# A change to a kernel

A Trainium2 kernel in Tile. Each change is traced through the code before it is run; then its result is given, and at the end why.

## The inputs

From the reference program:

~~~python
kernel_name = 'mk_xattn_ffn_d2_seqx_r4_45d20b'
~~~

The reference program's inputs, by name, type and shape:

~~~text
x: float32 [8, 512, 256]
ctx_512: float32 [8, 512, 128]
L0_xattn_Wk: float32 [256, 256]
L0_xattn_bk: float32 [256]
L0_xattn_Wq: float32 [256, 256]
L0_xattn_bq: float32 [256]
L0_xattn_Wv: float32 [256, 256]
L0_xattn_bv: float32 [256]
L0_xattn_Wck: float32 [128, 256]
L0_xattn_bck: float32 [256]
L0_xattn_Wcq: float32 [256, 256]
L0_xattn_bcq: float32 [256]
L0_xattn_Wcv: float32 [128, 256]
L0_xattn_bcv: float32 [256]
L0_xattn_Wp: float32 [256, 256]
L0_xattn_bp: float32 [256]
L0_ffn_w1: float32 [1024, 256]
L0_ffn_b1: float32 [1024]
L0_ffn_w2: float32 [256, 1024]
L0_ffn_b2: float32 [256]
L1_xattn_Wq: float32 [256, 256]
L1_xattn_bq: float32 [256]
L1_xattn_Wk: float32 [128, 256]
L1_xattn_bk: float32 [256]
L1_xattn_Wv: float32 [128, 256]
L1_xattn_bv: float32 [256]
L1_xattn_Wo: float32 [256, 256]
L1_xattn_bo: float32 [256]
L1_ffn_w1: float32 [1024, 256]
L1_ffn_b1: float32 [1024]
L1_ffn_w2: float32 [256, 1024]
L1_ffn_b2: float32 [256]
~~~

## The kernel

This version passes the check below. Parts that the changes do not touch are left out, as marked.

~~~python
import heapq
from contextlib import ExitStack
import concourse.bass as bass
from concourse import mybir
from concourse.masks import make_identity
F32 = mybir.dt.float32
F32R = mybir.dt.float32r
BF16 = mybir.dt.bfloat16
SYNC = mybir.DependencyInfo(mybir.DependencyClass.Sync, mybir.DependencyReason.DATA)
AF = mybir.ActivationFunctionType
ALU = mybir.AluOpType
AX = mybir.AxisListType
DRAM = bass.MemoryType.DRAM
NB, T, C, CC, H, D, FF = 8, 512, 256, 128, 16, 16, 1024
P = 128
NT = T // P
MAGIC = 12582912.0
NEG = -1e30
LN_EPS = 1e-5
VST = 20
NQK = 3
LEAD = 4.0
NEARLY = 5
TURNED = 3
FT = 2
BUFS = {
    "p": 14, "xa": 1, "xlt": 2, "cxt": 2, "qkt": 2, "ev": 2, "oc": 2, "rb": 1, "ys": 2, "yt": 1, "xb": 2,
    "fy": 1, "h": 1, "hq": 1, "hqt": 1, "xr": 1, "xqt": 2, "mx": 2, "vt": 2,
}
UNITS = (
    [(k, b) for b in range(6) for k in "SC"]
    + [("X", 0)]
    + [u for b in range(6, 8) for u in (("S", b), ("C", b), ("X", b - 5))]
    + [("X", b) for b in range(3, 8)]
)
NU = len(UNITS)
NG = 4 * NU
MAXS = {"X": [(p, (qt,)) for qt in range(NT) for p in (1, 0)]}
MAXS["S"] = [(p, qts) for qts in ((0, 2), (1,), (3,)) for p in (1, 0)]
EXPS = {"X": [(p, (kt,)) for kt in range(NT) for p in (0, 1)]}
EXPS["S"] = [(p, kts) for kts in ((0,), (1, 3), (2,)) for p in (0, 1)]
AVS = {"X": [(0,), (1,), (2,), (3,)], "S": [(0,), (1,), (2,), (3,)]}
for of in (MAXS, EXPS, AVS):
    of["C"] = of["X"]
MAX_STEPS, EXP_STEPS, AV_STEPS = (
    [(G, i) for G in range(NG) for i in range(len(of[UNITS[G // 4][0]]))] for of in (MAXS, EXPS, AVS)
)
CAPS = {"sm": 2, "st": 2, "av": 2, "gn": 3}
LAT = 0.06
PE_OUT = 0.2
SWITCH = 0.095
RATE = {
    "act": (0.171, 1 / 1202), "dve": (0.16, 1 / 962), "dve2": (0.16, 1 / 1500),
    "pool": (0.19, 1 / 1200), "pool2": (0.184, 1 / 471),
}
OVERLAP = {"act": 0.1, "dve": 0.085, "pool": 0.035}
class Plan:
    def __init__(self):
        self.clock = dict.fromkeys(("pe", "act", "dve", "pool", "sp", "dma"), 0.0)
        self.at = {}
        self.jobs = []
        self.rings = {tag: [0.0] * n for tag, n in BUFS.items()}
        self.free = dict.fromkeys(range(8), 0.0)
        self.caps = dict(CAPS)
        self.held = {use: [] for use in CAPS}
        self.turn = 0.0
        self.mode = "full"
    @property
    def now(self):
        return self.clock["pe"]
    def run(self, eng, us, *deps):
        t = max(self.clock[eng], self.now, *(d + LAT for d in deps)) + us
        self.clock[eng] = t - OVERLAP.get(eng, 0.0)
        return t
    def pe(self, cols, mode="full"):
        if mode != self.mode:
            self.clock["pe"] += SWITCH
            self.mode = mode
        self.clock["pe"] += 0.008 + cols / 2340
        return self.clock["pe"] + PE_OUT - LAT
    def would(self, kind, n, *deps):
        fixed, rate = RATE[kind]
        return max(self.clock[kind], self.now, *(d + LAT for d in deps)) + fixed + n * rate
    def op(self, kind, n, *deps):
        fixed, rate = RATE[kind]
        return self.run(kind.rstrip("2"), fixed + n * rate, *deps)
    def dma(self, kb, *deps, dims=2, rate=195):
        t = self.run("sp", 0.33 if dims == 2 else 0.65, *deps)
        self.clock["dma"] = max(self.clock["dma"], t + 0.95) + kb / rate
        return self.clock["dma"] + 0.35
    def until(self, *keys):
        while not all(k in self.at for k in keys):
            yield self.now + 0.2
        t = max((self.at[k] for k in keys), default=0.0)
        if t + LAT > self.now:
            yield t + LAT
        return t
    def take(self, tag):
        ring = self.rings[tag]
        while not ring:
            yield self.now + 0.2
        t = heapq.heappop(ring)
        if t + LAT > self.now:
            yield t + LAT
        return t
    def give(self, tag, t):
        heapq.heappush(self.rings[tag], t)
    def _best(self, use, n=1):
        if not self.caps[use]:
            return None
        now = self.now
        free = {i: max(t, now) for i, t in self.free.items()}
        if use == "sm":
            can = [(max(t, free[i + 1]), i) for i, t in free.items() if i % 2 == 0 and i + 1 in free]
            if not can:
                return None
            t, i = min(can)
            got = [i, i + 1]
        else:
            can = sorted((t, free.get(i ^ 1, 1e9) <= now, i) for i, t in free.items())
            if len(can) < n:
                return None
            got = [i for _, _, i in can[:n]]
            t = can[n - 1][0]
        held = self.held[use] = sorted(x for x in self.held[use] if x > now)
        k = len(held) - self.caps[use]
        if t <= now:
            t = max(self.free[i] for i in got)
        return max(t, held[k] if k >= 0 else 0.0), got
    def bank_at(self, use, n=1):
        best = self._best(use, n)
        return best and best[0]
    def bank_take(self, use, n=1):
        got = self._best(use, n)[1]
        self.caps[use] -= 1
        for i in got:
            del self.free[i]
        return got[0] if n == 1 else got
    def bank_give(self, use, i, t, last=True):
        if last:
            self.caps[use] += 1
            self.held[use].append(t)
        self.free[i] = t
        if use == "sm":
            self.free[i + 1] = t
    def start(self, job, prio=1):
        self.jobs.append([self.now, 0.0, prio, job])
    def run_jobs(self, before=None):
        while True:
            ready = [
                j for j in self.jobs if j[0] <= self.now and (not j[1] or before is None or j[0] < before)
            ]
            if not ready:
                return False
            j = min(ready, key=lambda j: (j[1] > 0, j[2], j[0]))
            was = self.now
            r = next(j[3], None)
            if r is None:
                self.jobs.remove(j)
            elif isinstance(r, tuple):
                j[0], j[1] = r[0], r[1]
            else:
                j[0], j[1] = r, 0.0
            if self.now > was:
                return True
FEED = {"rows": 2.2, "cols": 1.4, "full": 1.4}
PATIENCE = {"rows": 0.0, "cols": 3.0, "full": -3.0}
GQ, AHEAD = 4, 3
H1, H2 = {}, {}
DVE_HANDICAP = 0.3
class Readers:
    def __init__(self, eng, of, last):
        self.eng, self.of, self.last = eng, of, last
    def __getattr__(self, name):
        f = getattr(self.eng, name)
        def call(*args, **kw):
            r = f(*args, **kw)
            for a in (*args, *kw.values()):
                for i in self.of.get(a.tensor.name, ()) if isinstance(a, bass.AP) else ():
                    self.last[i][1].append(r.ins)
            return r
        return call
class Writer(Readers):
    def __init__(self, tc, *args):
        super().__init__(tc.nc.tensor, *args)
        self.tc = tc
    def matmul(self, out, *args, **kw):
        r = self.eng.matmul(out, *args, **kw)
        name = out.tensor.name
        for i in self.of[name]:
            if self.last[i][0] != name:
                for reader in self.last[i][1]:
                    self.tc.add_manual_dep(r.ins, reader.name, SYNC, reason="bank")
                self.last[i] = (name, [])
        return r
class Engines:
    def __init__(self, tc):
        nc = tc.nc
        with ExitStack() as guards:
            self.banks = [guards.enter_context(nc.psum_tensor(f"bank{i}", (P, T), F32)).ap() for i in range(8)]
        self.pairs = [
            nc.alloc_psum_tensor(f"pair{i}", (P, 2 * T), F32).ap().rearrange("p (a b) -> p a b", a=2) for i in range(4)
        ]
        of = {f"bank{i}": (i,) for i in range(8)}
        of.update({f"pair{i}": (2 * i, 2 * i + 1) for i in range(4)})
        last = [("", []) for _ in range(8)]
        self.tensor = Writer(tc, of, last)
        self.vector, self.scalar = (Readers(e, of, last) for e in (nc.vector, nc.scalar))
        self.gpsimd, self.sync = nc.gpsimd, nc.sync
def build(tc, A, out):
    nc = Engines(tc)
    ctx = ExitStack()
    ctx.enter_context(tc.manual_schedule())
    const = ctx.enter_context(tc.tile_pool(name="const", bufs=1))
    dram = ctx.enter_context(tc.tile_pool(name="dram", bufs=1, space=DRAM))
    work_stack, ffn_stack = ExitStack(), ExitStack()
    wp = work_stack.enter_context(tc.tile_pool(name="work", bufs=1))
    ffp = ffn_stack.enter_context(tc.tile_pool(name="ffn0", bufs=1, side="right"))
    plan = Plan()
    at, take, give, until = plan.at, plan.take, plan.give, plan.until
    op, dma = plan.op, plan.dma
    def tile(tag, shape, dtype, name, pool=wp):
        return pool.tile(shape, dtype, tag=tag, name=name, bufs=BUFS[tag])
    pairs, banks = nc.pairs, nc.banks
    def gen_bank():
        while (t := plan.bank_at("gn")) is None:
            yield plan.now + 0.2
        i = plan.bank_take("gn")
        if t + LAT > plan.now:
            yield pe_next(t)
        return banks[i], i
    def give_bank(i, t):
        plan.bank_give("gn", i, t)
    def pe_next(t=None):
        return (plan.now if t is None else t + LAT, 1.0)
    with tc.tile_pool(name="start", bufs=1) as start:
        ident_f = start.tile([P, P], F32, name="ident_f")
        make_identity(tc.nc, ident_f)
        ident_r = const.tile([P, P], F32R, name="ident_r")
        nc.vector.tensor_copy(ident_r, ident_f)
    ident = ident_r.bitcast(F32)
    mhalf = const.tile([P, NT], F32, name="mhalf")
    nc.vector.memset(mhalf, -0.5)
    zero = const.tile([P, 1], F32, name="zero")
    nc.vector.memset(zero, 0.0)
    one = const.tile([P, 1], F32, name="one")
    nc.vector.memset(one, 1.0)
    ones_sq = one.broadcast_to([P, P])
    ident2 = const.tile([P, 2, P], BF16, name="ident2")
    mask2 = const.tile([P, 2, P], BF16, name="mask2")
    with tc.tile_pool(name="start_b", bufs=1) as start:
        ident_b = start.tile([P, P], BF16, name="ident_b")
        nc.vector.tensor_copy(ident_b, ident)
        mask_b = start.tile([P, P], BF16, name="mask_b")
# ... lines 255 to 258 left out
        for dst, of in ((ident2, ident_b), (mask2, mask_b)):
# ... lines 260 to 262 left out
    qk_bias = wp.tile([P, 6, 2], F32, name="qk_bias")
    qk_t = [wp.tile([P, 4, 2, T], F32R, name=f"qk{i}") for i in range(NQK)]
    v_t = [wp.tile([P, NT, H * VST + 12], F32, name=f"v{i}") for i in range(BUFS["vt"])]
    def copy_ts(dst, src):
        nc.gpsimd.tensor_scalar(dst, src, 1.0, 0.0, ALU.mult, ALU.add)
    def evacuate(dst, src, n, *deps, bias=None):
        if plan.would("act", n, *deps) <= plan.would("dve", n, *deps) + DVE_HANDICAP:
            if bias is None:
                nc.scalar.copy(dst, src)
                return op("act", n, *deps)
            nc.scalar.activation(dst, src, AF.Identity, bias=bias)
            return op("act", n + 110, *deps)
        if bias is None:
            nc.vector.tensor_copy(dst, src)
        else:
            nc.vector.tensor_scalar(dst, src, bias, None, ALU.add)
        return op("dve", n, *deps)
    def turn(dst, src):
        nc.sync.dma_start(dst, src, transpose=True)
        t = plan.run("sp", 1.29)
        plan.clock["dma"] = max(plan.clock["dma"], t + 0.95) + 0.8
        return plan.clock["dma"] + 0.4
    def low_part(dst, full, high):
        nc.gpsimd.tensor_tensor(dst, full, high.bitcast(F32), ALU.subtract)
    def unmagic(dst, src):
        nc.gpsimd.tensor_scalar(dst, src, -MAGIC, 1.0, ALU.add, ALU.mult)
    WSRC = {}
    for key, names in (
        ("wa", ["Sq0", "Sq1", "Sk0", "Sk1", "Cq0", "Cq1", "Xq0", "Xq1"]),
        ("wb", ["Ck0", "Ck1", "Xk0", "Xk1"]),
        ("wv", ["Vs", "Wp", "Wo"]),
        ("wc", ["Vc", "Vx"]),
    ):
        for i, nm in enumerate(names):
            WSRC[nm] = A[key][i]
    BIDX = {"Sq": 0, "Sk": 1, "Cq": 2, "Ck": 3, "Xq": 4, "Xk": 5}
    WT = {nm: wp.tile([P, 2, 1 if nm in ("Ck", "Xk") else 2, P], F32, name=f"w_{nm}") for nm in BIDX}
    for nm in ("Vs", "Wp", "Wo", "Vc", "Vx"):
        WT[nm] = wp.tile([P, 1 if nm in ("Vc", "Vx") else 2, C], F32, name=f"w_{nm}")
    def weights_job():
        b6 = A["qk_bias"].rearrange("(g c d h) i u -> g c h d (i u)", g=2, c=2, h=2)
        for n, nm in enumerate(("Sq", "Sk", "Cq", "Ck", "Xq", "Xk")):
            for u in range(2):
                nk = WT[nm].shape[2]
                yield from take("oc")
                raw = tile("oc", [P, T], F32, f"raw_{nm}{u}")[:, : nk * P]
                nc.sync.dma_start(raw, WSRC[f"{nm}{u}"])
                t = dma(64 * nk)
                if n == 0 and u == 0:
                    for c, g, h in ((c, g, h) for c in range(2) for g in range(2) for h in range(2)):
                        p0 = 64 * c + 2 * g + h
# ... lines 314 to 316 left out
                for k in range(nk):
                    for h in range(2):
                        full = raw[:, k * P : (k + 1) * P].rearrange("p (g c d h) -> p h c d g", g=2, c=2, h=2)
                        dst = WT[nm][:, u, k].rearrange("p (c d g h) -> p h c d g", c=2, g=2, h=2)
                        (nc.vector if n < 2 else nc.gpsimd).tensor_copy(dst[:, h], full[:, h])
                        t = plan.run("dve" if n < 2 else "pool", 0.2)
                give("oc", t)
                at["w", nm, u] = t
            if n == 1:
                for v in ("Vs", "Vc", "Vx", "Wp", "Wo"):
                    nc.sync.dma_start(WT[v].rearrange("p k m -> p (k m)"), WSRC[v])
                    at["w", v] = dma(256)
    xlt, uses = {}, {}
    def used(key, tag, t):
        uses[key][0] -= 1
        uses[key][1] = max(uses[key][1], t)
        if not uses[key][0]:
            give(tag, uses[key][1])
    def stats(x, nm):
        st = wp.tile([P, NT, 6], F32, tag="bnst", name=f"st_{nm}", bufs=3)
        mv = wp.tile([P, NT, 2], F32, tag="bnmv", name=f"mv_{nm}", bufs=3)
        r = wp.tile([P, NT], F32, tag="rstd", name=f"r_{nm}", bufs=3)
        neg = wp.tile([P, NT], F32, tag="nmean", name=f"nm_{nm}", bufs=3)
# ... lines 340 to 351 left out
    def normalise(dst, src, nm, r, t):
        nc.gpsimd.tensor_scalar(dst, src, nm[:, t : t + 1], 1.0, ALU.add, ALU.mult)
        nc.gpsimd.tensor_scalar(dst, dst, r[:, t : t + 1], 0.0, ALU.mult, ALU.add)
        return plan.run("pool", 0.95)
# ... lines 356 to 359 left out
        x = tile("xa", [P, NT, C], F32, f"xa_{nm}")
# ... lines 361 to 373 left out
        xlt[key] = tile("xlt", [P, 2, T], F32, f"xlt_{nm}")
# ... lines 375 to 386 left out
        at[key] = tm
    def ctx_job(key, b, nm):
        yield from take("cxt")
        xlt[key] = tile("cxt", [P, 1, T], F32, f"cxt_{nm}")
        uses[key] = [3, 0.0]
        nc.sync.dma_start(xlt[key][:, 0], A["ctxT"][b])
        at[key] = dma(256)
    KIND = {
# ... lines 395 to 398 left out
    def src_key(kind, b, which):
        return (("K", kind, b), "cxt") if which == "K" else ((which, b), "xlt")
    qkt_t = {}
    def prep_job(n):
        kind, b = UNITS[n // 2]
        u = n % 2
        yield from take("qkt")
        tt = tile("qkt", [P, 4, T], F32R, f"qkt{n}")
# ... lines 407 to 435 left out
        qkt_t[n] = (tt.bitcast(F32), tl)
        at["qkt", n] = max(tl[0], th)
    def stack_job(n):
        yield from until(("qkt", n))
        tf, tl = qkt_t.pop(n)
        if n >= NQK:
            yield from until(("exp", 2 * (n - NQK) + 1))
        dst = qk_t[n % NQK].bitcast(F32)
        for r, parts in enumerate((slice(0, 4, 3), slice(1, 4, 2), slice(0, 3, 2))):
            yield (at["qkt", n] if r < 2 else tl[1]) + LAT
            for c in range(2):
                nc.sync.dma_start(
# ... lines 448 to 450 left out
                t = dma(256, dims=3)
        at["stack", 2 * n] = at["stack", 2 * n + 1] = t
        give("qkt", t)
    VW = {"S": ("Vs", "S"), "C": ("Vc", "K"), "X": ("Vx", "K")}
    def vprep_job(un):
        kind, b = UNITS[un]
        nm, which = VW[kind]
        key, ring = src_key(kind, b, which)
        if un == 0:
            yield from until(("qkt", 1))
        yield from until(key, ("w", nm))
        xs = xlt[key]
        nk = xs.shape[1]
        yield from take("vt")
        for t0 in (0, 2):
# ... lines 466 to 476 left out
            give_bank(pb, t)
        used(key, ring, tm)
        at["v", un] = t
    mx_t = {}
    def masks(ps, c, blocks, lhs, rhs):
        n = len(range(*blocks.indices(NT)))
        diag = ps.rearrange("p (a b) -> p a b", b=P)[:, blocks]
        rows = slice(64 * c, 64 * c + 64)
        for k in range(2):
            nc.tensor.matmul(
                diag, lhs[rows, k], rhs[rows, k].unsqueeze(1).broadcast_to([64, n, P]), start=False, stop=k == 1
            )
    def max_ready(s):
        G, i = MAX_STEPS[s]
        t = plan.bank_at("sm")
        if ("stack", G) not in at or t is None or (i == 0 and G % 2 == 0 and not plan.rings["mx"]):
            return None
        return max(at["stack", G], t)
    def max_one(s):
        G, i = MAX_STEPS[s]
        kind, _ = UNITS[G // 4]
        p, qts = MAXS[kind][i]
        n = G // 2
        if i == 0 and G % 2 == 0:
            heapq.heappop(plan.rings["mx"])
            mx_t[n] = tile("mx", [P, 2, 4, NT], F32, f"mx{n}")
        pb = plan.bank_take("sm")
        ps = pairs[pb // 2]
        pair = 2 * (G % 2) + p
        size = [(qt + 1) * P if kind == "S" else T for qt in qts]
        offs = [sum(size[:x]) for x in range(len(qts))]
        for off, w, qt in zip(offs, size, qts):
            for c in range(2):
                q, k = (qk_t[n % NQK][64 * c : 64 * c + 48, pair, x] for x in range(2))
                nc.tensor.matmul(
                    ps[:, c, off : off + w], q[:, qt * P : (qt + 1) * P], k[:, :w],
                    start=off == 0, stop=kind != "S",
                )
        t = plan.pe(sum(size), mode="rows")
        if kind == "S":
            first = size[0] // P - 1
            step = size[-1] // P
            for c in range(2):
                masks(ps[:, c], c, slice(first, first + (len(qts) - 1) * step + 1, step), ident2, mask2)
            t = plan.pe(2 * len(qts) * P, mode="rows")
        for off, w, qt in zip(offs, size, qts):
            nc.vector.tensor_reduce(
                mx_t[n][:, :, pair, qt], ps[:, :, off : off + w], AX.X, ALU.max, negate=True
            )
            t = op("dve", 2 * w, t)
        plan.bank_give("sm", pb, t)
        if s + 1 == len(MAX_STEPS) or MAX_STEPS[s + 1][0] != G:
            at["max", G] = t
    def rows_job(n):
        yield from until(("max", 2 * n), ("max", 2 * n + 1))
        m = mx_t.pop(n).rearrange("p c g t -> p t c g")
        hl = wp.tile([P, NT, 2, 2, 4], F32R, tag="mhl", name=f"mhl{n}", bufs=1)
        nc.vector.tensor_copy(hl[:, :, :, 0], m)
# ... lines 535 to 539 left out
        for qt in range(NT):
            nc.tensor.matmul(
                ps[:16, qt * P : (qt + 1) * P], hl[:, qt].rearrange("p c a g -> p (c a g)"), ident_r,
                start=True, stop=True,
            )
        t = plan.pe(2 * T)
        row = wp.tile([16, T], F32R, tag="mrow", name=f"mrow{n}", bufs=1)
        t = evacuate(row, ps[:16], T, t)
        give_bank(pb, t)
        yield t + LAT
        for c in range(2):
            nc.sync.dma_start(
                qk_t[n % NQK].bitcast(F32)[64 * c + 48 : 64 * c + 50, :, 0], row.bitcast(F32)[8 * c : 8 * c + 8]
            )
            t = dma(16, dims=3)
        at["rows", 2 * n] = at["rows", 2 * n + 1] = t
    p_t, p_at, av_t, scr_o = {}, {}, {}, {}
    def exp_ready(s):
        G, _ = EXP_STEPS[s]
        t = plan.bank_at("st", 2)
        if ("rows", G) not in at or t is None or len(plan.rings["p"]) < 2:
            return None
        return max(at["rows", G], t)
    def exp_one(s):
        G, i = EXP_STEPS[s]
        kind, _ = UNITS[G // 4]
        p, kts = EXPS[kind][i]
        n = G // 2
        pair = 2 * (G % 2) + p
        pb = plan.bank_take("st", 2)
        tp = [heapq.heappop(plan.rings["p"]) for _ in range(2)]
        pt = [tile("p", [P, T], F32, f"p{G}_{i}_{c}") for c in range(2)]
        ps, off = [banks[x] for x in pb], 0
        for kt in kts:
            q0 = kt * P if kind == "S" else 0
            w = T - q0
            for c in range(2):
                q, k = (qk_t[n % NQK][64 * c : 64 * c + 50, pair, x] for x in range(2))
                nc.tensor.matmul(
                    ps[c][:, off : off + w], k[:, kt * P : (kt + 1) * P], q[:, q0:],
                    start=off == 0, stop=kind != "S",
                )
                p_t[G, kt, 2 * p + c] = pt[c][:, off : off + w]
            off += w
        t = plan.pe(off, mode="rows")
        if s + 1 == len(EXP_STEPS) or EXP_STEPS[s + 1][0] != G:
            at["exp", G] = t
        if kind == "S":
            step = (T - kts[0] * P) // P
            for c in range(2):
                masks(ps[c], c, slice(0, (len(kts) - 1) * step + 1, step), mask2, ident2)
            t = plan.pe(2 * len(kts) * P, mode="rows")
        tm = t
        for c in range(2):
            nc.scalar.activation(pt[c][:, :off], ps[c][:, :off], AF.Exp, scale=0.25)
            t = op("act", off, tm, tp[c])
            plan.bank_give("st", pb[c], t, c == 1)
        for kt in kts:
            p_at[G, kt, p] = t
    def av_ready(s):
        G, i = AV_STEPS[s]
        t = 0.0 if i else plan.bank_at("av")
        ps = [p_at.get((G, kt, p)) for kt in AVS[UNITS[G // 4][0]][i] for p in range(2)]
        if ("v", G // 4) not in at or None in ps or t is None:
            return None
        return max(*ps, at["v", G // 4], t)
    def av_part(s):
        G, i = AV_STEPS[s]
        un, g = G // 4, G % 4
        kind, _ = UNITS[un]
        kts = AVS[kind][i]
        if i == 0:
            av_t[G] = plan.bank_take("av")
        last = i == len(AVS[kind]) - 1
        for kt in kts:
            for j in range(4):
                h = 4 * g + j
                p = p_t.pop((G, kt, j))
                n = p.shape[-1]
                nc.tensor.matmul(
                    banks[av_t[G]][32 * j : 32 * j + 32, T - n :], v_t[un % 2][:, kt, h * VST : h * VST + 32],
                    p, start=kt == 0, stop=kt == kts[-1] and last,
                )
            t = plan.pe(4 * n + 30, mode="cols")
        for _ in range(2 * sum(ks[0] in kts for _, ks in EXPS[kind])):
            give("p", t)
        if last:
            at["av", G] = t
            if g == 3:
                give("vt", t)
    def evac_job(G):
        yield from until(("av", G))
        n = G // 2
        if G % 2 == 0:
            scr_o[n] = dram.tile([8, 32, T], F32, tag="scro", name=f"scro{n}", bufs=3)
        yield from take("ev")
        ev = tile("ev", [P, T], F32, f"ev{G}")
        i = av_t.pop(G)
        t = evacuate(ev, banks[i], T)
        plan.bank_give("av", i, t)
        yield t + LAT
        nc.sync.dma_start(scr_o[n][4 * (G % 2) : 4 * (G % 2) + 4].rearrange("h r n -> (h r) n"), ev)
        at["o", G] = dma(256)
        give("ev", at["o", G])
    y_t, ysum = {}, {}
    def post_job(n):
        kind, b = UNITS[n // 2]
        u = n % 2
        yield from until(("o", 2 * n + 1))
        zt = wp.tile([P, 32], F32, tag="z", name=f"z{n}", bufs=2)
        nc.sync.dma_start(zt, scr_o[n][:, D, :].rearrange("h (i e) -> h i e", e=32))
        t = dma(16, dims=3)
        yield from take("oc")
        o = tile("oc", [P, T], F32, f"oc{n}")
        nc.sync.dma_start(o, scr_o.pop(n)[:, :D, :])
        to = dma(256, dims=3)
        yield t + LAT
        r = wp.tile([P, 32], F32, tag="zr", name=f"zr{n}", bufs=2)
        nc.vector.reciprocal(r, zt)
        yield plan.run("dve", 0.27) + LAT
        d = dram.tile([8, T], F32, tag="scrz", name=f"scrz{n}", bufs=2)
        nc.sync.dma_start(d.rearrange("h (i e) -> h i e", e=32), r)
        yield dma(16) + LAT
        yield from take("rb")
        rb = tile("rb", [P, T], F32, f"rb{n}")
        nc.sync.dma_start(rb, d.unsqueeze(1).broadcast_to([8, D, T]))
        yield max(dma(256, dims=3), to) + LAT
        if kind == "S":
            yield from take("ys")
            y = ysum[b, u] = tile("ys", [P, T], F32, f"ys{n}")
            nc.gpsimd.tensor_tensor(y, o, rb, ALU.mult)
            t = op("pool2", T)
            give("rb", t)
            give("oc", t)
            at["ys", b, u] = t
            return
        if u == 0:
            yield from take("yt")
            y_t[kind, b] = tile("yt", [P, 2, T], F32, f"yt{n}")
        y = y_t[kind, b][:, u]
        nc.gpsimd.tensor_tensor(y, o, rb, ALU.mult)
        t = op("pool2", T)
        give("rb", t)
        give("oc", t)
        if kind == "C":
            nc.gpsimd.tensor_tensor(y, y, ysum.pop((b, u)), ALU.add)
            t = op("pool2", T)
            give("ys", t)
        at["y", kind, b, u] = t
    xb_t = {}
    def outproj_job(kind, b):
        key = ("0" if kind == "C" else "1", b)
        cvec = "c0" if kind == "C" else "c1"
        n = 2 * UNITS.index((kind, b))
        yield from until(("o", 2 * n + 1), cvec, *([("x3", b)] if kind == "X" else []))
        yield from take("xb")
        xb = xb_t[key] = tile("xb", [P, NT, C], F32, f"xb_{key[0]}{b}")
        nc.sync.dma_start(xb, A["x"][b] if kind == "C" else x3_d[b])
        yield dma(512) + LAT
        for t in range(NT):
            nc.gpsimd.tensor_tensor(xb[:, t], xb[:, t], W[cvec], ALU.add)
            yield op("pool2", C)
        nm = "Wp" if kind == "C" else "Wo"
        yield from until(("y", kind, b, 0), ("y", kind, b, 1), ("w", nm))
        yt = y_t.pop((kind, b))
        for t0 in (0, 2):
            ps, pb = yield from gen_bank()
            for t in (t0, t0 + 1):
                for k in range(2):
                    yield pe_next()
                    nc.tensor.matmul(
                        ps[:, (t - t0) * C : (t - t0 + 1) * C], yt[:, k, t * P : (t + 1) * P], WT[nm][:, k],
                        start=(k == 0), stop=(k == 1),
                    )
                    tm = plan.pe(4 * C)
            x = xb[:, t0 : t0 + 2, :]
            nc.vector.tensor_tensor(x, ps.rearrange("p (t c) -> p t c", t=2), x, ALU.add)
            t = op("dve", T, tm)
            give_bank(pb, t)
        give("yt", tm)
        at["x2" if kind == "C" else "x4", b] = t
    def last_heads_job():
        key = ("X", NB - 1)
        yield from until(("y", *key, 0))
        yt = y_t[key]
        yield from take("rb")
        ytok = tile("rb", [P, T], F32, "ytok").rearrange("p (t h d) -> p t h d", t=NT, d=D)
        for i, G in enumerate((NG - 2, NG - 1)):
            yield from take("oc")
            yield from until(("av", G))
            o = tile("oc", [P, T], F32, f"ol{i}")
            bank = av_t.pop(G)
            t = evacuate(o, banks[bank], T)
            plan.bank_give("av", bank, t)
            yield pe_next(t)
            ps, pb = yield from gen_bank()
            for k in range(NT):
                nc.tensor.matmul(ps[:, k * P : (k + 1) * P], o[:, k * P : (k + 1) * P], ident, start=True, stop=True)
            t = plan.pe(4 * T)
            give("oc", t)
            ps4 = ps.rearrange("p (t h r) -> p t h r", t=NT, h=4)
            rz = wp.tile([P, 32], F32, tag="zr", name=f"rz{i}", bufs=2)[:, :16].rearrange("p (t h) -> p t h", t=NT)
# ... lines 742 to 756 left out
    def last_proj_job():
# ... lines 758 to 760 left out
        xb = tile("xb", [P, NT, C], F32, f"xb_1{b}")
# ... lines 762 to 767 left out
        yt = y_t["X", b]
# ... lines 769 to 788 left out
        st = wp.tile([P, NT, 6], F32, tag="bnst", name="st_l", bufs=3)
        mv = wp.tile([P, NT, 2], F32, tag="bnmv", name="mv_l", bufs=3)
        rs = wp.tile([P, NT], F32, tag="rstd", name="r_l", bufs=3)
# ... lines 792 to 836 left out
    x2_d = dram.tile([NB, P, NT, C], F32, name="x2_d")
    x3_d = dram.tile([NB, P, NT, C], F32, name="x3_d")
    x4_d = dram.tile([NB, P, NT, C], F32, name="x4_d")
    y4_d = dram.tile([NB, P, NT, C], F32, name="y4_d")
    W = {}
    def row_bcast(name, n, pool):
        t = pool.tile([P, n], F32, name=f"bc_{name}")
        nc.sync.dma_start(t, A[name].broadcast_to([P, n]))
        return t
    def clip_recip(dst_inv, src, lo):
        nc.vector.tensor_scalar(src, src, lo, None, ALU.max)
        nc.vector.reciprocal(dst_inv, src)
    def small(n, tag, nm):
        return ffp.tile([P, n], F32, tag=tag, name=nm, bufs=2)
    def store_x2(b, x, t):
        yield t + LAT
        nc.sync.dma_start(x2_d[b], x)
        at["x2d", b] = dma(512)
        give("xb", at["x2d", b])
# ... lines 856 to 997 left out
    def ffn0_weights_job():
# ... lines 999 to 1001 left out
        for name, shape, ws in (("w1", [2, FF], "ws1"), ("w2", [8, C], "ws2")):
            W[name] = ffp.tile([P] + shape, BF16, name=f"l0{name}")
# ... lines 1004 to 1007 left out
            s = wp.tile([P, 4], F32, name=f"l0{name}s")
# ... lines 1009 to 1017 left out
            W[ws] = ffp.tile([P, 1], F32, name=f"l0{ws}")
            inv = ffp.tile([P, 1], F32, name=f"l0{ws}i")
# ... lines 1020 to 1033 left out
    w1q_d = dram.tile([P, 2, FF], BF16, name="w1q_d")
    w2q_d = dram.tile([P, 8, C], BF16, name="w2q_d")
    wsc = const.tile([P, 2], F32, name="wsc")
    amax4 = const.tile([P, NB + 1], F32, name="amax4")
    def all_max(ps, src, dst):
        nc.tensor.matmul(ps[:, :P], src.broadcast_to([P, P]), ident, start=True, stop=True)
        nc.vector.tensor_reduce(dst, ps[:, :P], AX.X, ALU.max)
    def ffn1_weights_job():
        yield from until("ffn0", ("exp", 20))
        for i, (name, shape, dst) in enumerate((("w1", [2, FF], w1q_d), ("w2", [8, C], w2q_d))):
# ... lines 1044 to 1047 left out
            s = wp.tile([P, 4], F32, name=f"l1{name}s")
# ... lines 1049 to 1058 left out
            inv = wp.tile([P, 1], F32, name=f"l1{name}i")
# ... lines 1060 to 1074 left out
    def cvec_job(name, wkey, vcols, brow, after):
# ... lines 1076 to 1080 left out
        vs = [wp.tile([P, 2], F32, name=f"cv{i}_{name}") for i in range(len(vcols))]
        for v, col in zip(vs, vcols):
            nc.sync.dma_start(v, A[col])
            dma(1)
        W[name] = row_bcast(brow, C, wp)
        yield dma(256) + LAT
        for v in vs[1:]:
# ... lines 1088 to 1097 left out
        at[name] = op("dve", C, t)
        give_bank(pb, at[name])
    def ln4_job(b):
        yield from until(("x4", b))
        x = xb_t.pop(("1", b))
        nc.sync.dma_start(x4_d[b], x)
        tx = dma(512)
# ... lines 1105 to 1108 left out
        for t in range(NT):
            te = normalise(y[:, t, :], x[:, t, :], neg, r, t)
        give("xb", max(te, tx))
        yield te + LAT
        nc.sync.dma_start(y4_d[b], y)
        te = dma(512)
        a = wp.tile([P, 2], F32, tag="a4", name=f"a4{b}", bufs=2)
        for t in range(0, NT, 2):
            nc.vector.tensor_reduce(
                a[:, t // 2 : t // 2 + 1], y[:, t : t + 2], AX.XY, ALU.max, apply_absolute_value=True
            )
            yield op("dve", 2 * C)
# ... lines 1121 to 1124 left out
    def init_job():
        yield from take("ev")
        ones = tile("ev", [4, T], F32, "ones_rows")
        nc.gpsimd.memset(ones, 1.0)
        t1 = plan.run("pool", 0.5)
        for i, t in enumerate(qk_t):
# ... lines 1131 to 1137 left out
            if i == 1:
                for v in v_t:
# ... lines 1140 to 1143 left out
                    plan.run("pool", 1.3)
        give("ev", te)
    def series(jobs):
        for j in jobs:
            yield from j
    def inputs_jobs():
        for kind, b in UNITS:
            if kind == "S":
                yield from ln_job(("S", b), lambda b=b: A["x"][b], f"s{b}", 7)
            else:
                yield from ctx_job(("K", kind, b), b, f"{kind}{b}")
            if kind == "X":
                yield from ln_job(("X", b), lambda b=b: x3_d[b], f"x{b}", 2)
    plan.start(series(rows_job(n) for n in range(2 * NU)), 0)
    plan.start(series(evac_job(G) for G in range(NG - 2)), 0)
# ... lines 1159 to 1161 left out
    plan.start(series(prep_job(n) for n in range(2 * NU)), 2)
    plan.start(series(stack_job(n) for n in range(2 * NU)), 0)
    plan.start(series(vprep_job(un) for un in range(NU)), 2)
    plan.start(series(post_job(n) for n in range(2 * NU - 1)), 1)
    plan.start(series(outproj_job(k, b) for k, b in UNITS[:-1] if k != "S"), 1)
    early = {"y4": {}}
    def early_job():
        yield from until("l1w")
        ffn_stack.close()
        pool = early["pool"] = ctx.enter_context(tc.tile_pool(name="early", bufs=1, side="right"))
        early["w1q"] = pool.tile([P, 2, FF], BF16, name="w1q")
        nc.sync.dma_start(early["w1q"], w1q_d)
        early["b1c"] = pool.tile([P, 8], F32, name="b1c")
        early["magic"] = pool.tile([P, 2], F32, name="magic")
# ... lines 1176 to 1179 left out
        for b in range(NEARLY):
            yield from until(("y4", b))
            early["y4"][b] = pool.tile([P, NT, C], F32, tag="y4", name=f"y4_{b}", bufs=NEARLY)
            nc.sync.dma_start(early["y4"][b], y4_d[b])
            dma(512)
    plan.start(series(ffn0_in_job(b) for b in range(NB)), 1)
    plan.start(series([ffn0_job(b) for b in range(NB)] + [early_job()]), 1)
    plan.start(series(ln4_job(b) for b in range(NB - 1)), 1)
    plan.start(cvec_job("c0", "wp_raw", ["l0_bv", "l0_bcv"], "l0_bp", ("exp", 0)), 4)
    plan.start(series([ffn0_weights_job(), ffn1_weights_job()]), 1)
    plan.start(last_heads_job(), 0)
    plan.start(last_proj_job(), 1)
    plan.start(turn_job(), 5)
    plan.start(cvec_job("c1", "wo_raw", ["l1_bv"], "l1_bo", ("exp", 20)), 4)
    def place(steps, s):
        if s == len(steps):
            return NG
        G, i = steps[s]
        return G + i / sum(g == G for g, _ in steps[max(0, s - 8) : s + 9])
    m_at = [place(MAX_STEPS, s) for s in range(len(MAX_STEPS) + 1)]
    e_at = [place(EXP_STEPS, s) for s in range(len(EXP_STEPS) + 1)]
    m = e = a = 0
    idle = 0
    while plan.jobs or a < len(AV_STEPS):
        ready = {
            "a": av_ready(a) if a < len(AV_STEPS) else None,
            "e": exp_ready(e) if e < len(EXP_STEPS) else None,
            "m": max_ready(m) if m < len(MAX_STEPS) else None,
        }
        can = {k: t is not None and t + LAT <= plan.now for k, t in ready.items()}
        before = plan.now
        ahead = m_at[m] - e_at[e]
        feed = {"m": plan.clock["dve"] - before, "e": plan.clock["act"] - before}
        can["m"] = can["m"] and ahead < LEAD
        urgent = [(feed[k], k) for k in "me" if can[k] and feed[k] < FEED[plan.mode]]
        if plan.run_jobs(0.0 if urgent else ready["a"] - PATIENCE[plan.mode] if can["a"] else None):
            idle = 0
            continue
        if any(can.values()):
            k = min(urgent)[1] if urgent else "a" if can["a"] else min((feed[k], k) for k in "me" if can[k])[1]
            if k == "a":
                av_part(a)
                a += 1
            elif k == "m":
                max_one(m)
                m += 1
            else:
                exp_one(e)
                e += 1
            idle = 0
        else:
            times = [t + LAT for t in ready.values() if t is not None] + [max(j[0], plan.now) for j in plan.jobs]
            plan.clock["pe"] = max(before + 1e-3, min(times, default=before))
            idle += 1
            assert idle < 20000, (m, e, a)
    work_stack.close()
    fp = ctx.enter_context(tc.tile_pool(name="tail", bufs=1))
    E = early["pool"]
    w1q, b1c = early["w1q"], early["b1c"]
    magic, unmag = early["magic"][:, 0:1], early["magic"][:, 1:2]
    w2q = fp.tile([P, 8, C], BF16, name="w2q")
    y4 = {}
    def batch_tile(b, what):
        pool, tag, bufs = (E, "y4", NEARLY) if b < NEARLY else (fp, "y4b", NB - NEARLY)
        return pool.tile([P, NT, C], F32, tag=tag, name=f"{what}_{b}", bufs=bufs)
    for b in range(NB):
        y4[b] = early["y4"].get(b)
        if y4[b] is None:
            y4[b] = batch_tile(b, "y4")
            nc.sync.dma_start(y4[b], y4_d[b])
    nc.sync.dma_start(w2q, w2q_d)
    b2r = row_bcast("l1_b2", C, fp)
    def scales(col, widx, nm):
        s = E.tile([P, 3], F32, name=f"sc_{nm}")
        all_max(banks[0], col, s[:, 0:1])
        nc.vector.tensor_scalar(s[:, 0:1], s[:, 0:1], 1e-6, 1.0 / 127.0, ALU.max, ALU.mult)
        nc.vector.reciprocal(s[:, 1:2], s[:, 0:1])
        nc.vector.tensor_tensor(s[:, 2:3], s[:, 0:1], wsc[:, widx : widx + 1], ALU.mult)
        return s
    am = E.tile([P, 2], F32, name="am")
# ... lines 1260 to 1262 left out
    g = fp.tile([P, 8, NB, T], F32, name="g")
    gmax = fp.tile([P, 2 * NB + 3], F32, name="gmax")
# ... lines 1265 to 1268 left out
    def quantise(b):
        y = y4[b]
        if b < TURNED:
            yq = yt_t[b] = E.tile([P, 2, T], BF16, tag="yt", name=f"tyt{b}", bufs=2)
# ... lines 1273 to 1277 left out
        else:
            yq = fp.tile([P, NT, C], BF16, tag="yq", name=f"tyq{b}", bufs=2)
            nc.gpsimd.tensor_scalar(y, y, sx[:, 1:2], MAGIC, ALU.mult, ALU.add)
            unmagic(yq, y)
            yt = E.tile([P, NT, 2, P], BF16, tag="yt", name=f"tyt{b}", bufs=2)
            turn(yt.rearrange("p t k n -> p (t k) n"), yq.rearrange("p t c -> p (t c)"))
            yt_t[b] = yt.rearrange("p t k n -> p k t n")
        x4[b] = batch_tile(b, "x4")
        nc.sync.dma_start(x4[b], x4_d[b])
    quantise(0)
    b1s = E.tile([P, 8], F32, name="b1s")
    nc.vector.tensor_scalar(b1s, b1c, sx[:, 2:3], None, ALU.mult)
    quantise(1)
    for b in range(NB):
        yt = yt_t[b]
        for f in range(8):
            ps = banks[2 + (8 * b + f) % 6]
            for k in range(2):
                nc.tensor.matmul(ps, w1q[:, k, f * P : (f + 1) * P], yt[:, k, :], start=(k == 0), stop=(k == 1))
            nc.scalar.activation(g[:, f, b, :], ps, AF.Gelu, scale=sx[:, 2:3], bias=b1s[:, f : f + 1])
            if f == 1 and b + 2 < NB:
                quantise(b + 2)
            for i, (bc, f0, f1) in enumerate(cuts):
                if (bc, f1) == (b, f + 1):
                    nc.vector.tensor_reduce(
                        gmax[:, i : i + 1], g[:, f0:f1, b, :], AX.XY, ALU.max, apply_absolute_value=True
                    )
    nc.vector.tensor_reduce(am[:, 1:2], gmax[:, : len(cuts)], AX.X, ALU.max)
    sg = scales(am[:, 1:2], 1, "g")
    b2s = fp.tile([P, C], F32, name="b2s")
    tail = Plan()
    KINDS = {"act": (0.28, 1 / 1200), "dve": (0.07, 1 / 1920), "pool": (0.24, 1 / 1200)}
    gq_t, gq_at = {}, {}
    def quickest(n, dep, handicap):
        end = {k: max(tail.clock[k], dep + LAT) + f + n * r + handicap.get(k, 0.0) for k, (f, r) in KINDS.items()}
        k = min(end, key=end.get)
        tail.clock[k] = end[k] - handicap.get(k, 0.0)
        return k, tail.clock[k]
    def quantise_g(i):
        b, t2 = i // 2, i % 2
        gq = gq_t[i] = fp.tile([P, 8, C], BF16, tag="gq", name=f"gq{i}", bufs=GQ)
        step = 4 if i == 0 else 8
        first = []
        for f in range(0, 8, step):
            gs = g[:, f : f + step, b, t2 * C : (t2 + 1) * C]
            k, t = quickest(step * C, 0.0, H1)
            if k == "act":
                nc.scalar.activation(gs, gs, AF.Identity, scale=sg[:, 1:2], bias=magic)
            elif k == "dve":
                nc.vector.tensor_scalar(gs, gs, sg[:, 1:2], MAGIC, ALU.mult, ALU.add)
            else:
                nc.gpsimd.tensor_scalar(gs, gs, sg[:, 1:2], MAGIC, ALU.mult, ALU.add)
            first.append((f, gs, t))
        for f, gs, t in first:
            dst = gq[:, f : f + step]
            k, t = quickest(step * C, t, H2)
            if k == "act":
                nc.scalar.activation(dst, gs, AF.Identity, bias=unmag)
            elif k == "dve":
# ... lines 1337 to 1340 left out
    def add_b2(b):
        for t in range(NT):
            nc.gpsimd.tensor_tensor(x4[b][:, t], x4[b][:, t], b2s, ALU.add)
            tail.clock["pool"] += 0.69
    for i in range(AHEAD):
        quantise_g(i)
    nc.vector.tensor_scalar(b2s, b2r, sg[:, 2:3], None, ALU.mult)
    add_b2(0)
    for i in range(2 * NB):
        b, t2 = i // 2, i % 2
        if i + AHEAD < 2 * NB:
            quantise_g(i + AHEAD)
        if t2 == 0 and b + 1 < NB:
            add_b2(b + 1)
        gq = gq_t.pop(i)
# ... lines 1356 to 1375 left out
    def wa(w):
        return [w[:, perm[u]].reshape(2, P, P).transpose(1, 0, 2).reshape(P, 2 * P) for u in range(2)]
    def wide(w, n):
        k = w.shape[0] // P
        return w.reshape(k, P, n).transpose(1, 0, 2)
# ... lines 1381 to 1408 left out
def kernel(**inputs):
# ... lines 1410 to 1414 left out
    A = {
        k[3:]: nc.dram_tensor(k, a.shape, mybir.dt.from_np(a.dtype), kind="ExternalInput").ap()
        for k, a in arrays.items()
    }
    out = nc.dram_tensor("out_0", (NB, P, NT, C), F32, kind="ExternalOutput").ap()
# ... lines 1420 to 1425 left out
~~~

## The check

Each version is built for the chip and then run in the instruction-level simulator with its race detector on. The run must end, and the outputs must be finite and agree with the reference within bounds. A version can fail by a data race, a semaphore race, a deadlock, NaN or inf, wrong values, a read of memory that it has not written, or a refusal by the build. The simulator fills memory that was never written with NaN and refuses most reads of bytes that still belong to an earlier tile. Tile gives a tile its slot at its first write; tiles of one tag take their slots in the order in which the code first writes them, while other ready work may be reordered; a deadlock over slots is found when the kernel is built. The race detector takes semaphore waits and drains, with what follows from them, as order. Queue order serves between TensorE's matmuls and transposes, except in the row-tile case below; on another engine it does not order a compute instruction's write after an earlier compute instruction's read, whatever the distance. It also counts as data races, when nothing orders them, two engines on one PSUM bank and 32-partition quadrant, reads included; two matmuls from different row tiles of one tiling mode into one bank and quadrant; and two Pool instructions in which different Q7 cores both read or both write the same 16 partitions, the cores being counted from each operand's start partition. A wait on an engine's compute instruction covers its earlier compute instructions. Most reads of SBUF or PSUM bytes last written under another tensor's name are refused, padding included.

## Change 1, to the kernel above

~~~diff
--- before.py
+++ after.py
@@ -48,7 +48,7 @@
 CAPS = {"sm": 2, "st": 2, "av": 2, "gn": 3}
 LAT = 0.06
 PE_OUT = 0.2
-SWITCH = 0.095
+SWITCH = 0.165
 RATE = {
     "act": (0.171, 1 / 1202), "dve": (0.16, 1 / 962), "dve2": (0.16, 1 / 1500),
     "pool": (0.19, 1 / 1200), "pool2": (0.184, 1 / 471),
@@ -59,6 +59,7 @@
         self.clock = dict.fromkeys(("pe", "act", "dve", "pool", "sp", "dma"), 0.0)
         self.at = {}
         self.jobs = []
+        self.gaps, self.acts = [], []
         self.rings = {tag: [0.0] * n for tag, n in BUFS.items()}
         self.free = dict.fromkeys(range(8), 0.0)
         self.caps = dict(CAPS)
@@ -70,11 +71,13 @@
         return self.clock["pe"]
     def run(self, eng, us, *deps):
         t = max(self.clock[eng], self.now, *(d + LAT for d in deps)) + us
+        if t - us > self.clock[eng] + 0.02 and eng in ("dve", "act"): self.gaps.append((eng, self.clock[eng], t - us))
         self.clock[eng] = t - OVERLAP.get(eng, 0.0)
         return t
     def pe(self, cols, mode="full"):
         if mode != self.mode:
             self.clock["pe"] += SWITCH
+            self.nsw = getattr(self, "nsw", 0) + 1
             self.mode = mode
         self.clock["pe"] += 0.008 + cols / 2340
         return self.clock["pe"] + PE_OUT - LAT
@@ -155,6 +158,7 @@
             j = min(ready, key=lambda j: (j[1] > 0, j[2], j[0]))
             was = self.now
             r = next(j[3], None)
+            if self.now > was: self.acts.append((was, self.now, 'job'))
             if r is None:
                 self.jobs.remove(j)
             elif isinstance(r, tuple):
@@ -163,7 +167,7 @@
                 j[0], j[1] = r, 0.0
             if self.now > was:
                 return True
-FEED = {"rows": 2.2, "cols": 1.4, "full": 1.4}
+FEED = {"rows": 2.4, "cols": 1.2, "full": 1.2}
 PATIENCE = {"rows": 0.0, "cols": 3.0, "full": -3.0}
 GQ, AHEAD = 4, 3
 H1, H2 = {}, {}
@@ -207,6 +211,8 @@
         self.tensor = Writer(tc, of, last)
         self.vector, self.scalar = (Readers(e, of, last) for e in (nc.vector, nc.scalar))
         self.gpsimd, self.sync = nc.gpsimd, nc.sync
+WG = lambda G: G // 2
+NQKG = 2 * NQK
 def build(tc, A, out):
     nc = Engines(tc)
     ctx = ExitStack()
@@ -1199,6 +1205,8 @@
     m_at = [place(MAX_STEPS, s) for s in range(len(MAX_STEPS) + 1)]
     e_at = [place(EXP_STEPS, s) for s in range(len(EXP_STEPS) + 1)]
     m = e = a = 0
+    WHY, WIN = {}, {}
+    import collections
     idle = 0
     while plan.jobs or a < len(AV_STEPS):
         ready = {
@@ -1227,11 +1235,52 @@
                 exp_one(e)
                 e += 1
             idle = 0
+            plan.acts.append((before, plan.now, k))
         else:
+            def why_m():
+                if m >= len(MAX_STEPS): return "mdone"
+                G, i = MAX_STEPS[m]
+                if ("stack", G) not in at or at["stack", G] + LAT > plan.now:
+                    if ("qkt", WG(G)) not in at: return "m-noqkt"
+                    return "m-stackdma" if ("exp", G - NQKG) in at or G < NQKG else "m-ring"
+                if plan.bank_at("sm") is None or plan.bank_at("sm") + LAT > plan.now: return "m-bank"
+                return "m-other"
+            def why_e():
+                if e >= len(EXP_STEPS): return "edone"
+                G, i = EXP_STEPS[e]
+                if ("rows", G) not in at or at["rows", G] + LAT > plan.now: return "e-rows"
+                if plan.bank_at("st", 2) is None or plan.bank_at("st", 2) + LAT > plan.now: return "e-bank"
+                if len(plan.rings["p"]) < 2: return "e-p"
+                return "e-other"
+            def why_a():
+                if a >= len(AV_STEPS): return "adone"
+                G, i = AV_STEPS[a]
+                if i == 0 and plan.bank_at("av") is None: return "a-bank"
+                if ("v", G // 4) not in at: return "a-v"
+                return "a-p"
+            KEY = (why_m(), why_e(), why_a())
             times = [t + LAT for t in ready.values() if t is not None] + [max(j[0], plan.now) for j in plan.jobs]
             plan.clock["pe"] = max(before + 1e-3, min(times, default=before))
+            plan.acts.append((before, plan.now, KEY[:2]))
+            WHY[KEY] = WHY.get(KEY, 0) + plan.now - before
+            WIN[int(before // 50)] = WIN.get(int(before // 50), 0) + plan.now - before
             idle += 1
             assert idle < 20000, (m, e, a)
+    import bisect
+    for eng in ("dve", "act"):
+        CNT = {}
+        st = [x[0] for x in plan.acts]
+        for g, a0, a1 in plan.gaps:
+            if g != eng: continue
+            i = max(0, bisect.bisect(st, a0) - 1)
+            while i < len(plan.acts) and plan.acts[i][0] < a1:
+                o = min(a1, plan.acts[i][1]) - max(a0, plan.acts[i][0])
+                if o > 0: CNT[plan.acts[i][2]] = CNT.get(plan.acts[i][2], 0) + o
+                i += 1
+        print("PLAN DVEIDLE", eng, round(sum(CNT.values())), sorted(((round(v), k) for k, v in CNT.items()), key=str, reverse=True)[:12], f"bank frag")
+    print("PLAN why", sorted(((round(v), k) for k, v in WHY.items()), reverse=True)[:25])
+    print("PLAN win", {k: round(v) for k, v in sorted(WIN.items())})
+    print("PLAN", {k: round(v) for k, v in plan.clock.items()}, f"NSW {plan.nsw} {plan.nsw*SWITCH:.0f}")
     work_stack.close()
     fp = ctx.enter_context(tc.tile_pool(name="tail", bufs=1))
     E = early["pool"]
~~~

### Trace

**Step 1. Hunks in order.**
- `SWITCH` 0.095 → 0.165: a planner cost. It names no memory.
- `self.gaps, self.acts = [], []` in `Plan.__init__`: Python lists.
- `run` appends to `gaps`; `pe` counts `nsw`.
- `run_jobs` appends `(was, self.now, 'job')` to `acts`.
- `FEED` becomes rows 2.4, cols 1.2, full 1.2.
- `WG` and `NQKG = 6` are added at module level.
- `WHY, WIN` and `import collections` are added in `build`.
- The main loop appends to `acts`, defines `why_m`, `why_e`, `why_a` on idle, and fills `WHY` and `WIN`.
- After the loop, `import bisect`, a tally and prints run before `work_stack.close()`.

No instruction, tile, tag, shape or semaphore is added. What changes is the order in which instructions are emitted, since `plan.clock["pe"]` and `urgent` steer it, and also the PSUM banks that the planner takes and the engine that `evacuate` picks.

**Step 2. Does the added Python raise?**
`run` computes `t - us > self.clock[eng] + 0.02` before the clock is rewritten; `eng` is always a clock key, because `op` strips the "2". `gaps` exists in every `Plan`, including `tail`. `plan.nsw` is read at the end. The first `max_one` calls `plan.pe(..., mode="rows")` while `mode` is "full", so `nsw` has been set. The condition `t - us > ...` alters no value of `t`.

**Step 3. Do the diagnostics alter planner state?**
`why_m` reads `at["stack", G]` only after the membership test short-circuits. `("qkt", WG(G))` uses n = G//2, which is the key `prep_job` sets. `plan.bank_at` calls `_best`, whose only write is `self.held[use] = sorted(x for x in ... if x > now)`. Doing that twice at one `now` gives the same list, and later calls have a larger `now`. A cap of zero returns None, which `is None or` catches. `why_e` and `why_a` index only below the lengths. The helpers pop nothing.

**Step 4. Name clashes in `build`.**
The tally binds `eng`, `CNT`, `st`, `g`, `a0`, `a1`, `i`, `o` as locals of `build`. Do generators rely on an outer `g` or `st`? `plan.jobs` is empty when the loop ends, so no pending generator reads them. `g` is rebound by `g = fp.tile(...)` before `quantise_g` runs. `at`, `op`, `take`, `dma`, `tile` are not rebound. `m`, `e`, `a` become cells read by the helpers, with unchanged values.

**Step 5. Sorting and hashing.**
`acts[i][2]` is 'job', a letter or a pair of strings: all hashable. Mixed kinds would fail to compare in a tie, but that sort has `key=str`. `WHY` keys are all triples of strings, so their plain sort compares. The while loop tests `i < len(plan.acts)` and increments `i` each trip, so it ends.

**Step 6. Can the new order break ring accounting?**
Take "p", 14 slots. `exp_one` pops two and makes two tiles; `exp_ready` demands at least two. `av_part` gives back `2 * sum(ks[0] in kts ...)`. For kind X, i=0, kts=(0,): two entries match, 4 slots returned, against 4 popped by the two exp steps of kt 0. For S, kts=(1,): two entries with ks[0]=1 return 4, whose tiles also hold kt 3. Is kt 3 still needed then? `give` precedes the AV of kt 3, since `AVS["S"]` runs 0,1,2,3. A later exp may thus write a new "p" tile when the oldest slot still has a reader ahead in code order.

**Step 7. Following that question.**
The ring counts slots, so the number of live tiles matters. For S, tiles made are kt 0: 4, kt (1,3): 4, kt 2: 4. After AV i=1, 8 are given back while 4 of them are live until i=3. Code order of first writes could then exceed 14 live tiles: 14 counted plus 4 early-returned. But `ks[0] in kts` must be read with the tuple: `EXPS["S"]` entries are (p, (1,3)), so ks[0]=1 and the early return is real.

With slots taken at the first write and one tag taken in code order, a new tile whose slot's old tile has a reader later on TensorE could wait in a cycle only if its exp is needed before that AV. That takes all 14 slots held by live tiles between AV i=1 and AV i=3 of an S group. At i=1 the kt (1,3) exps are done. The count outstanding must be 14 real tiles plus a further pair before i=3. The passing code has this same window, and its result hangs on how far exp runs ahead. The new FEED "cols" 1.2 makes leaving AV less eager, and SWITCH 0.165 does not alter that comparison directly; "rows" 2.4 lets exp continue slightly more once in rows mode. The exposure remains possible, not shown; the planned order cannot be computed by hand.

**Step 8. Untallied tags.**
`scro` has bufs=3 with no `take`. `evac_job` makes `scr_o[n]`, and `post_job(n)` reads it last. Post waits on the single "rb" and on "oc", so it lags by DMA latencies, roughly one or two half units. The change of microseconds per switch adds planned time between AVs, which gives post more planned room. `mhl`, `mrow` (bufs=1) and `z`, `scrz` sit in series jobs, where each finishes its reads before the next job writes.

**Step 9. PSUM under reordering.**
`Writer.matmul` adds a Sync dependency to each recorded reader when `self.last[i][0] != name`, whatever the order. Example: pair0 used for max, read by `nc.vector.tensor_reduce`; then bank1 taken for "st": i=1, last name "pair0", so the matmul waits on that reduce. In the other direction pair0 has `of` (0,1), and its first matmul waits on readers of both banks. Same-name reuse is tracked by tile history. The Trainium skill says two row tiles may not write one bank at once: the halves c=0 and c=1 go to `ps[:, c]` or `banks[pb[c]]`, different banks, and a later user of the other row tile waits on the reader, which waited on the old matmul.

**Step 10. `evacuate` switching engines.**
ScalarE or VectorE reads PSUM and writes fp32 or F32R SBUF; both are legal for either choice, and `Readers` wraps both. Results are the same copy or bias add.

**Step 11. Planner stall and pool order.**
Can `idle` reach 20000? Each job still advances by `now + 0.2` polls, and the resource conditions are untouched. `early_job` still runs after all of `ffn0_job` in its series and after "l1w"; the bodies of those jobs are left out, so their tags are not judged.

**Step 12. Weighing.**
No access, operand or value is new. Values cannot change beyond engine choice, and races are closed by the manual dependency line and tracked tiles. The riskiest spot is slot pressure on "p" under the shifted order, which would show as a deadlock at build; nothing printed shows it met, and `len(plan.rings["p"]) < 2` bounds the pressure in part. The forecast is a pass.

Verdict before the run: it passes the check (chance of passing: 87 in 100).

### Result

The version deadlocked.

~~~text
DeadlockException: Deadlock detected!
Tile p11_3_0_2127 (needed by I-2137, InstActivation from kernel.py::181) is waiting for a slot of tag 'p' of pool 'work' (bufs=14); all of that tag's slots are held by p10_2_0_1998, p10_2_1_1999, p10_3_0_2021, p10_3_1_2022, p10_4_0_2036, p10_4_1_2037, p10_5_0_2062, p10_5_1_2063, p11_0_0_2072, p11_0_1_2073, p11_1_0_2095, p11_1_1_2096, p11_2_0_2110, p11_2_1_2111.
If the tiles on a line above must be live at the same time, raise bufs= for their tag or give some of them another tag.
  line 1469, in kernel: with tile.TileContext(nc) as tc:
~~~

## Trying a fix

Steps 6 and 7 already found the mechanism. The message's four held tiles `p10_2_*` and `p10_3_*` are G 10's `(1, 3)` tiles, counted free after AV i=1. The other ten are `p10_4_*`, `p10_5_*` and six of G 11, so the ring reads 10 of 14 and admits `p11_3_0`. The new `SWITCH` and `FEED` only move the order.

~~~diff
--- before.py
+++ after.py
@@ -628,5 +628,5 @@
                 )
             t = plan.pe(4 * n + 30, mode="cols")
-        for _ in range(2 * sum(ks[0] in kts for _, ks in EXPS[kind])):
+        for _ in range(2 * sum(ks[-1] in kts for _, ks in EXPS[kind])):
             give("p", t)
         if last:
~~~

With `ks[-1]`, an S group returns 4, 0, 4 and 4 slots over its AV steps, still 12, and C and X are unchanged. Counted slots then match live tiles. An S group needs at most 12 of 14, so its exps can always finish and the planner does not stall. The planned order moves once more, and an untallied tag could yet be met; the printed waits make that less likely. Chance of passing: 82 in 100.

The patched version passed the check.

The run confirms that returning the four slots at block 3 clears this deadlock with the change's `SWITCH` and `FEED` left in place; the patched version was not run on a chip. The patch cures the fault. It gives up only the earlier hand-back, so an exp step of a group after the S group may be emitted later. For the tag `p` the printed code shows no second place to mend.

## Why change 1 failed

A slot is safely counted free, whatever order the planner emits, only once the last reader of its tile has been emitted. In this kernel, which enters `tc.manual_schedule()`, the message fits an emitted order that is kept on each engine: an instruction that waits for a slot is then not helped by a release that depends on it or on work held behind it. That reading of `tc.manual_schedule()` is inferred from its name and the message. The original kernel had the same early return, and only its emission order kept it from this deadlock.

On a chip. The build stops while the instructions are being ordered, so no program exists and nothing reaches a chip.

The trace in hindsight. Step 7 found the fault and then let it go, closing with "possible, not shown". The missing sum is short: in that window the planner counts four slots fewer in use than there are live tiles, so one more exp step can suffice once 14 tiles are live, and the change retunes exactly what chooses between exp and AV.

Step 7 also held that a cycle needs the new tile's exp to be needed before the late AV. That is too narrow if it means that the AV itself reads the new tile: no AV step of group 10 reads `p11_3`; it is enough that work ahead of the AV steps that release the slots waits, on TensorE, for its exp or for ScalarE work behind it.

Step 7 also waved `SWITCH` aside. It advances `plan.clock["pe"]`, and `feed` is an engine clock minus that time, so dearer switches can make exp urgent sooner.

Step 12 leans on `len(plan.rings["p"]) < 2` to bound the pressure in part, but that list contains the early returns, so in this window the guard counts four slots too many. Step 11's "the resource conditions are untouched" is true and beside the point, since the condition was already unsound.

To carry over. When a change retunes a planner that orders instructions, check that each slot it counts as free is returned only after the tile's last reader, above all where one tile holds several blocks. If the count is wrong in some window, an earlier pass shows only that one order missed it.
